# A change to a kernel

A Trainium2 kernel in raw Bass. Each change is traced through the code before it is run; then its result is given, and at the end why.

## The inputs

The reference program's inputs, by name, type and shape:

~~~text
x: float32 [4, 128, 512]
ctx_512: float32 [4, 2048, 256]
L0_xattn_Wq: float32 [512, 512]
L0_xattn_bq: float32 [512]
L0_xattn_Wk: float32 [256, 512]
L0_xattn_bk: float32 [512]
L0_xattn_Wv: float32 [256, 512]
L0_xattn_bv: float32 [512]
L0_attn_D: float32 [512]
L0_attn_Lambda_re: float32 [64]
L0_attn_Lambda_im: float32 [64]
L0_attn_log_dt: float32 [512]
L0_attn_W_re: float32 [512, 64]
L0_attn_W_im: float32 [512, 64]
L0_ffn_w_gate: float32 [512, 8]
L0_ffn_b_gate: float32 [8]
L0_ffn_W1: float32 [8, 512, 2048]
L0_ffn_b1: float32 [8, 2048]
L0_ffn_W2: float32 [8, 2048, 512]
L0_ffn_b2: float32 [8, 512]
~~~

## The kernel

This version passes the check below. Parts that the changes do not touch are left out, as marked.

~~~python
from contextlib import ExitStack
import concourse.bass as bass
from concourse import mybir
F32 = mybir.dt.float32
F32R = mybir.dt.float32r
I32 = mybir.dt.int32
U32 = mybir.dt.uint32
ALU = mybir.AluOpType
ACT = mybir.ActivationFunctionType
AX = mybir.AxisListType.X
P = 128
NB, LQ, D = 4, 128, 512
LK, DC = 2048, 256
NS = 64
NE, DM = 8, 2048
DCH, CCH, MCH = D // P, DC // P, DM // P
KCH = LK // P
NQ = 4
KPQ = KCH // NQ
AH, BL = 16, 8
HG = P // AH
CT = 4
TW = P // CT
MAXW = NE + (NB * LQ - NE) // TW
META = MAXW + 2
RING = 10
HALVES = [(p, h) for p in (0, 2, 1, 3, 4, 5, 7, 6, 8, 9, 10) for h in range(2)]
NSLOT = len(HALVES) + 1
UNITS = 8
HN = 1024 // CT
HC = HN // P
EPS = 1e-5
NO_TOKEN = 1024
ROUND = 1.5 * 2.0 ** 23
TWO_PI = 6.283185307179586
TABLES = {}
_at = 0
for _name, _n in (("ident", P), ("ones", P), ("cos_f", P), ("sin_f", P), ("cos_t", P), ("sin_t", P),
                  ("pick", P + BL - 1), ("own", HG), ("token", NB), ("earlier", P), ("iota", P), ("blocks", NB), ("rank_e", NE),
                  ("before_e", (NE + 1) * NE)):
    TABLES[_name] = (_at, _at + _n)
    _at += _n
TABLE_COLS = _at
COLS = 149
K1 = 16
WK = DC + 4
S_BANK = [0, 1, 2, 3]
T0, T1, T2, O_BANK = 4, 5, 6, 7
H_BANK, Y_BANK, PART_BANK = (1, 2), 0, (7, 5, 6)
SUMS = CT - 1
FILLS = [(S_BANK[d], ("wqk", d)) for d in range(DCH)]
FILLS += [((T0, T1, T2, O_BANK)[b], ("xnT", b)) for b in range(NB)] + [(S_BANK[3], ("bias",))]
FILLS += [(S_BANK[c], ("q", c)) for c in range(CCH)] + [(O_BANK, ("qb", 0))]
FILLS += [(S_BANK[j], ("s", 0, j)) for j in range(NQ)] + [(T0, ("qb", 1))]
for _b in range(NB - 1):
    for _j in range(NQ):
        FILLS += [((T1, T2)[_j % 2], ("pT", _b, _j)), (S_BANK[_j], ("s", _b + 1, _j))]
    FILLS.append((O_BANK, ("pv", _b)))
    if _b:
        FILLS += [(T0, ("anT", _b - 1)), (T0, ("av", _b - 1))]
FILLS += [(T1, ("pT", 3, 0)), (T2, ("pT", 3, 1)), (T0, ("anT", 2)), (T1, ("pT", 3, 2)), (O_BANK, ("pv", 3)),
          (T2, ("pT", 3, 3)), (T0, ("av", 2)), (T0, ("anT", 3)), (T0, ("av", 3))]
FILLS += [((*S_BANK, T1, T2)[_f % 6], ("k1", _f)) for _f in range(K1)]
FILLS += [(T1, ("uc", 0)), (T2, ("us", 0)), (T0, ("k2",)), (S_BANK[2], ("uc", 1)), (S_BANK[3], ("us", 1)),
          (S_BANK[0], ("k3", 0)), (S_BANK[1], ("k3", 1)), (O_BANK, ("uc", 2)), (T0, ("us", 2)), (S_BANK[0], ("y", 0)),
          (T1, ("uc", 3)), (T2, ("us", 3)), (S_BANK[1], ("y", 1)), (S_BANK[2], ("x2T", 0)), (S_BANK[3], ("y", 2)),
          (S_BANK[2], ("lg", 0)), (O_BANK, ("x2T", 1)), (T0, ("y", 3)), (O_BANK, ("lg", 1)), (T1, ("x2T", 2)),
          (T1, ("lg", 2)), (T2, ("x2T", 3)), (T2, ("lg", 3)), (S_BANK[0], ("route",)), (T0, ("hotT",)),
          *(((T1, T2, O_BANK, T0)[b], ("b2", b)) for b in range(NB))]
FILLS += [(S_BANK[c], ("xs", c)) for c in range(DCH)] + [(O_BANK, ("meta",))]
FILL_NO = {}
FILL_COUNT = [0] * 8
for _bank, _what in FILLS:
    FILL_COUNT[_bank] += 1
    FILL_NO[_what] = (_bank, FILL_COUNT[_bank])
def perceiver_layer(nc, x, ctx, ctx_turned, wq_t, wkb_t, bkq, wv, bv, log_dt, w_ri, lam, d_skip,
                    w_gate, b_gate, w1, b1, w2, b2, times, tables, out):
    sends_ahead = nc.dram_tensor("sends_ahead", (3, NB), F32, kind="Internal").ap()
    with ExitStack() as stack:
        def sb(name, shape, dt=F32):
            return stack.enter_context(nc.sbuf_tensor(name, shape, dt))
        def sem(name):
            return stack.enter_context(nc.semaphore(name))
        bank = stack.enter_context(nc.psum_tensor("bank", [P, 8, 512], F32))
        def next_at():
            return -(-nc.sbuf_base // 32) * 32
        ring_at = next_at()
        ring = sb("ring", [P, RING, 4096])
        x_ext = sb("x_ext", [P, NB, D + 2])
        x_sb = x_ext[:, :, 0:D]
        work_at = next_at()
        work = sb("work", [P, 4096])
# ... lines 93 to 104 left out
        def table(name):
            lo, hi = TABLES[name]
            return tab[:, lo:hi]
# ... lines 108 to 128 left out
        def by_heads(v):
            return v.rearrange("p a h -> p (a h)").rearrange("p (g n) -> p g n", n=4 * HG)
        a_mags = [by_heads(v) for v in (u_sb, b_tab[:, 0:4, :], b_tab[:, 4:8, :], b_tab[:, 0:4, :])]
        def heads(v):
            return v.rearrange("p (g h) -> p g h", h=HG)
        def steps_of(first, last):
            return slice(HG * first, HG * last)
        wk_at = 4 * D - DCH * WK
        wk_sb = late[:, wk_at:4 * D].rearrange("p (e c) -> p e c", e=DCH)
        spectra = [[half[:, i * D:(i + 1) * D] for i in range(4)] for half in (work[:, 2048:4096], probs)]
        xn2_t = wri[:, 1, :].rearrange("p (c n) -> p c n", c=DCH)
        wv_sb = hbuf[:].rearrange("p (c n) -> p c n", c=CCH)
# ... lines 141 to 144 left out
        xw = small[:, NE * MCH:NE * MCH + DCH * TW].rearrange("p (c n) -> p c n", c=DCH)
        y_pair = nc.alloc_sbuf_tensor_at("y_pair", [P, 4608], F32, offset=hbuf_at)
        y_out = [y_pair[0:TW, 512 + 3584 * i:1024 + 3584 * i] for i in range(2)]
        y_sum = tab[0:TW, P:P + D]
        meta_prob = small[:, 256:256 + META]
        meta_token = small[0:TW, 256 + META:256 + 2 * META].bitcast(U32)
        b2_sb, hot_t = wri[:, 0, :], kfreq[:, 0, 0:P]
        h_t = [hbuf[:, i * HN:(i + 1) * HN] for i in range(2)]
# ... lines 153 to 161 left out
        def col(n):
            _next[0] += n
            assert _next[0] <= COLS
            return cols[:, _next[0] - n:_next[0]]
        lam_c, decay, times_c = col(2), col(1), col(AH + BL + 3)
        step_l, phase_c = times_c[:, 0:AH + BL], times_c[:, AH + BL:]
        step_mag, step_ph = col(AH + BL), step_l
        bn6, mv = col(6), col(2 * NB)
        rstd, var_eps, m_half = col(NB), col(NB), col(NB)
# ... lines 171 to 177 left out
        spare = row_stats
        out_token = lam_c[0:TW, :].bitcast(U32)
        prob_now = col(1)
        logits = tab[:, TABLES["pick"][0]:TABLES["pick"][0] + NB * NE].rearrange("p (b e) -> p b e", e=NE)
        rt0 = TABLES["cos_f"][0]
        def route(i, n):
            return tab[:, rt0 + i:rt0 + i + n]
# ... lines 185 to 206 left out
        def spread(at, n):
            return hbuf[:, at:at + NB * n].rearrange("p (b n) -> p b n", b=NB)
# ... lines 209 to 215 left out
        d_sb = kfreq[0:1, 1, :]
        filled = [sem(f"bank{k}_filled") for k in range(8)]
        drained = [sem(f"bank{k}_drained") for k in range(8)]
        place_loaded = [sem(f"place{k}_loaded") for k in range(NSLOT)]
        ctx_loaded = [sem(f"ctx{k}_loaded") for k in range(4)]
# ... lines 221 to 229 left out
        dve_step = sem("dve_step")
# ... lines 231 to 248 left out
        xw_ready = sem("xw_ready")
        stages_done = sem("stages_done")
        h_turned = [sem(f"h{s}_turned") for s in range(2)]
        h_biased = [sem(f"h{s}_biased") for s in range(2)]
        h_relu = [sem(f"h{s}_relu") for s in range(2)]
        prob_set = sem("prob_set")
        y_part_ready, y_summed = sem("y_part_ready"), sem("y_summed")
        send_turn, rows_sent = sem("send_turn"), [sem(f"rows{i}_sent") for i in range(2)]
        rows_written, prob_ready = sem("rows_written"), sem("prob_ready")
        def weight_room(j):
            if j % NSLOT == len(HALVES):
                return x_ext[:].rearrange("p b n -> p (b n)")[:, 0:2048]
            p, h = HALVES[j % NSLOT]
            place = ring[:, p, :] if p < RING else work[:]
            return place[:, h * 2048:(h + 1) * 2048]
        def weight_loaded(eng, j):
            eng.wait_ge(place_loaded[j % NSLOT], 16 * (j // NSLOT + 1))
        def after_fill(eng, what):
            b, n = FILL_NO[what]
            eng.wait_ge(filled[b], n)
        def after_read(eng, what):
            b, n = FILL_NO[what]
            eng.wait_ge(drained[b], n)
        def may_fill(eng, what):
            b, n = FILL_NO[what]
            if n > 1:
                eng.wait_ge(drained[b], n - 1)
            return bank[:, b, :]
        def did_fill(ins, what):
            ins.then_inc(filled[FILL_NO[what][0]], 1)
        def may_read(eng, what):
            after_fill(eng, what)
            return bank[:, FILL_NO[what][0], :]
        def did_read(ins, what):
            ins.then_inc(drained[FILL_NO[what][0]], 1)
        def sorted_tokens(eng, c, copy):
            src = may_read(eng, ("xs", c))
            did_read(copy(xs_t[:, c, 0:NB * P], src), ("xs", c))
        def window_row(offset, i):
            return nc.s_assert_within(offset + i * TW, 0, NB * P,
                                      skip_runtime_bounds_check_because="windows cover only the tokens there are")
        def first_layer(e, s, k):
            return weight_room(UNITS * e + 2 * s + k).rearrange("p (d m) -> p d m", d=2)
        def second_layer(e, s, c):
            return weight_room(UNITS * e + 4 + 2 * s + c).rearrange("p (j n) -> p j n", j=CT)
        block = stack.enter_context(nc.Block())
        @block.sync
        def _(sp):
            sp.dma_start(dt_sb, log_dt.partition_broadcast(P)).then_inc(params_loaded, 16)
            sp.dma_start(wk_sb, wkb_t).then_inc(qk_loaded, 16)
            def load_wq(d):
                sp.dma_start(wq_sb[:, d, :, :], wq_t[d]).then_inc(wq_loaded[d], 16)
            def load_x(b):
                sp.dma_start(x_sb[:, b, :], x[b * P:(b + 1) * P, :]).then_inc(x_loaded[b], 16)
# ... lines 303 to 311 left out
            def load_turned(b):
                sp.dma_start(ctx_t[b], ctx_turned[b].rearrange("(c p) n -> p c n", p=P)) \
                    .then_inc(ctx_loaded[2 * (b % 2)], 16)
            def load_context(b):
                sp.dma_start(ring[:, 2 * (b % 2) + 1, :], ctx[b].rearrange("(p k) c -> p (k c)", p=P)) \
                    .then_inc(ctx_loaded[2 * (b % 2) + 1], 16)
# ... lines 318 to 333 left out
            def load_unit(j):
                e, u = divmod(j, UNITS)
                src = w1[e, u] if u < 4 else w2[e, u - 4]
                dst = weight_room(j)
                sp.dma_start(dst, src).then_inc(place_loaded[j % NSLOT], 16)
# ... lines 339 to 357 left out
            last = [sp.value_load(win_i[0:1, e + 1:e + 2], min_val=0, max_val=MAXW) for e in range(NE)]
            for j in range(NSLOT, NE * UNITS):
                e, u = divmod(j - NSLOT, UNITS)
                sp.wait_ge(stages_done, UNITS * last[e] + u + 1)
                weight_loaded(sp, j - NSLOT)
                load_unit(j)
        @block.scalar
        def _(act):
            act.dma_start(lam_c, lam).then_inc(params_loaded, 16)
            act.dma_start(times_c, times).then_inc(params_loaded, 16)
            act.dma_start(bkq_sb, bkq.rearrange("(e p) k -> p e k", p=P)).then_inc(bkq_loaded, 16)
            act.dma_start(wg_sb[:], w_gate.rearrange("(c p) e -> p c e", p=P)).then_inc(gate_loaded, 16)
            act.dma_start(bg_sb[:], b_gate.partition_broadcast(P)).then_inc(gate_loaded, 16)
            act.wait_ge(params_loaded, 48)
            act.activation(decay, lam_c[:, 0:1], ACT.Exp).then_inc(dt_ready, 1)
            act.activation(dt_sb, dt_sb, ACT.Exp).then_inc(dt_ready, 1)
            act.wait_ge(dt_ready, 2)
            act.wait_ge(step_ph_ready, 1)
            def turns(first, last):
                for i in range(first, last):
                    if i < AH:
                        dst, shift = a_tab[:, :, steps_of(i, i + 1)], phase_c[:, 0:1]
                    else:
                        dst, shift = heads(b_sin1[:, i - AH, :]), phase_c[:, 1:2]
                    ins = act.activation(dst, heads(dt_sb), ACT.Identity, scale=step_ph[:, i:i + 1], bias=shift)
                    if i % 2:
                        ins.then_inc(turns_ready, 1)
            def a_sines(i):
                act.wait_ge(a_phase_ready, 2 * i + 2)
                sines = a_tab[:, :, steps_of(max(4 * i, 1), 4 * i + 4)]
                act.activation(sines, sines, ACT.Sin, scale=-TWO_PI).then_inc(a_sin_ready, 1)
            def b_sines(i):
                act.wait_ge(b_turned_ready, 2 * i + 2)
                sines = b_sin1[:, max(4 * i, 1):4 * i + 4, :]
                act.activation(sines, sines, ACT.Sin, scale=-TWO_PI).then_inc(b_sin_ready, 1)
                act.wait_ge(half_ready, 2)
                sines = b_sin2[:, max(4 * i, 1):4 * i + 4, :]
                act.activation(sines, sines, ACT.Sin, scale=-TWO_PI, bias=quarter).then_inc(b_sin_ready, 1)
            def weights_copy(d):
                src = may_read(act, ("wqk", d))
                act.activation(wqk[:, d, :], src[:, 0:DC], ACT.Identity)
                did_read(act.activation(wqb[:, d:d + 1], src[:, DC:DC + 1], ACT.Identity), ("wqk", d))
            def turned_rows(b):
                src = may_read(act, ("xnT", b))
                did_read(act.activation(xn1_t[:, :, b * P:(b + 1) * P], src.rearrange("p (c n) -> p c n", c=DCH),
                                        ACT.Identity), ("xnT", b))
            turns(1, AH)
            for d in range(DCH):
                weights_copy(d)
            turned_rows(1)
            turned_rows(3)
            src = may_read(act, ("bias",))
            did_read(act.activation(qbias, src[:, 0:3], ACT.Identity), ("bias",))
            a_sines(0)
            after_read(act, ("bias",))
            src = may_read(act, ("q", 0))
            did_read(act.activation(q_t[:, 0, :], src, ACT.Identity, bias=qbias[:, 0:1]), ("q", 0))
            turns(AH + 1, AH + BL // 2)
            a_sines(1)
            a_sines(2)
            turns(AH + BL // 2, AH + BL)
            a_sines(3)
            def softmax_exp(b, j):
                if j == 0:
                    act.wait_ge(rmax_ready, b + 1)
                if b > 0:
                    after_fill(act, ("pT", b - 1, j))
                src = may_read(act, ("s", b, j))
                did_read(act.activation(probs[:, j * 512:(j + 1) * 512], src, ACT.Exp,
                                        bias=nbias[:, b:b + 1], accum_out=rsum[:, NQ * b + j:NQ * b + j + 1]),
                         ("s", b, j))
            def turned_gate_rows(b):
                src = may_read(act, ("x2T", b))
                if b > 0:
                    after_fill(act, ("lg", b - 1))
                did_read(act.activation(xn2_t, src.rearrange("p (c n) -> p c n", c=DCH), ACT.Identity), ("x2T", b))
            def a_magnitudes(first, last):
                act.wait_ge(step_mag_ready, 1)
                for step in range(first, last):
                    i = step // 4
                    if step == 12:
                        act.wait_ge(a_mags_used, 2)
                    k = step % 4
                    ins = act.activation(a_mags[i][:, :, steps_of(k, k + 1)], heads(dt_sb), ACT.Exp,
                                         scale=step_mag[:, step:step + 1])
                    if step % 4 == 3:
                        ins.then_inc(a_mags_ready, 1)
            def b_magnitudes(first, last):
                act.wait_ge(a_mags_used, 3 if first >= 4 else 4)
                for k in range(first, last):
                    if k == 0:
                        act.wait_ge(wri_loaded, 16)
                        act.activation(b_tab[0:NS, 0, :], wri[0:NS, 0, :], ACT.Identity)
                        ins = act.activation(b_tab[NS:P, 0, :], wri[NS:P, 1, :], ACT.Identity, scale=-1.0)
                    else:
                        ins = act.activation(b_tab[:, k, :], dt_sb, ACT.Exp, scale=step_mag[:, AH + k:AH + k + 1])
                    if k % 4 == 3:
                        ins.then_inc(b_mags_ready, 1)
            def turned_probs(b, j):
                src = may_read(act, ("pT", b, j))
                if b > 0:
                    after_fill(act, ("pv", b - 1))
                did_read(act.activation(probs_t[:, KPQ * j:KPQ * j + KPQ, :],
                                        src.rearrange("p (k n) -> p k n", k=KPQ), ACT.Identity),
                         ("pT", b, j))
            softmax_exp(0, 0)
# ... lines 464 to 506 left out
            act.wait_ge(b_phase_ready, BL // 2)
            act.activation(pick_r[:], table("pick"), ACT.Identity).then_inc(pick_ready, 1)
            after_fill(act, ("pv", 3))
            for q in range(K1 // 2):
                for f in (2 * q, 2 * q + 1):
                    after_read(act, ("k1", f))
                n = D * 2 // K1
                act.activation(k_hi[:, :, n * q:n * (q + 1)], k_parts[:, :, n * q:n * (q + 1)], ACT.Identity) \
                    .then_inc(k_hi_ready, 1)
            src = may_read(act, ("k3", 1))
            did_read(act.activation(kfreq[:, 1, :], src, ACT.Identity), ("k3", 1))
            def rows_high(b):
                act.wait_ge(xn2_ready, b + 1)
                act.activation(xn2_hi[b], xn2[:, b, :], ACT.Identity).then_inc(xn2_hi_ready, 1)
            for b in range(NB):
                turned_gate_rows(b)
                rows_high(b)
            after_fill(act, ("k3", 1))
            act.dma_start(b1_sb, b1).then_inc(bias_loaded, 16)
            act.wait_ge(lsub_ready, 1)
            act.activation(lexp, lsub, ACT.Exp).then_inc(lexp_ready, 1)
            src = may_read(act, ("hotT",))
            did_read(act.activation(hot_t, src[:, 0:P], ACT.Identity), ("hotT",))
            act.wait_ge(windows_ready, 2)
            bounds = [act.value_load(win_i[0:1, e:e + 1], min_val=0, max_val=MAXW) for e in range(2)]
            offset = act.value_load(off_i[0:1, 0:1], min_val=0, max_val=NB * P)
            for c in range(0, DCH, 2):
                sorted_tokens(act, c, lambda dst, src: act.activation(dst, src, ACT.Identity))
            def output_moved(w, k):
                act.wait_ge(stages_done, UNITS * w + UNITS)
                act.wait_ge(prob_set, w + 1)
                act.wait_ge(y_summed, SUMS * w + (SUMS if k == 1 else k))
                act.wait_ge(drained[PART_BANK[k - 1]], FILL_COUNT[PART_BANK[k - 1]])
                rows = slice(k * TW, (k + 1) * TW)
                act.activation(y_sum if k == 1 else bank[0:TW, PART_BANK[k - 1], :], bank[rows, Y_BANK, :], ACT.Identity, scale=prob_now[rows]) \
                    .then_inc(y_part_ready, 1)
            def hidden_relu(e, w, s):
                for c in range(HC):
                    act.wait_ge(h_biased[s], HC * w + c + 1)
                    here = h_t[s][:, c * P:(c + 1) * P]
                    act.activation(here, here, ACT.Relu).then_inc(h_relu[s], 1)
            act.wait_ge(bias_loaded, 16)
            for c in range(DCH):
                after_read(act, ("xs", c))
            act.wait_ge(pad_ready, 1)
            for e in range(NE):
                if e > 0:
                    bounds.append(act.value_load(win_i[0:1, e + 1:e + 2], min_val=0, max_val=MAXW))
                    offset = act.value_load(off_i[0:1, e:e + 1], min_val=0, max_val=NB * P)
                with act.If(bounds[e] < bounds[e + 1]):
                    with act.Fori(bounds[e], bounds[e + 1]) as w:
                        first_row = window_row(offset, w - bounds[e])
                        act.wait_ge(stages_done, UNITS * w + 4)
                        act.activation(xw, xs_t[:, :, bass.ds(first_row, TW)], ACT.Identity).then_inc(xw_ready, 1)
                        output_moved(w, 1)
                        output_moved(w, 2)
                        output_moved(w, 3)
                        hidden_relu(e, w, 0)
                        hidden_relu(e, w, 1)
            for k in range(1, CT):
                output_moved(bounds[NE], k)
        @block.vector
        def _(dve):
            steps = [0]
            def link(ins):
                steps[0] += 1
                ins.then_inc(dve_step, 1)
                dve.wait_ge(dve_step, steps[0])
            dve.memset(m_half, -0.5).then_inc(half_ready, 1)
            dve.memset(quarter, TWO_PI / 4).then_inc(half_ready, 1)
            dve.wait_ge(dt_ready, 2)
            dve.tensor_scalar(step_mag, step_l, decay, -1.0, ALU.mult, ALU.mult).then_inc(step_mag_ready, 1)
            dve.tensor_scalar(step_ph, step_l, lam_c[:, 1:2], 1.0 / TWO_PI, ALU.mult, ALU.mult) \
                .then_inc(step_ph_ready, 1)
            def phases(turns, whole, n, ready):
                dve.wait_ge(turns_ready, n)
                if n > 1:
                    dve.wait_ge(*((a_phase_ready, n - 1) if n <= AH // 2 + 1 else (b_phase_ready, n - AH // 2 - 1)))
                link(dve.tensor_scalar(whole, turns, ROUND, ROUND, ALU.add, ALU.subtract))
                dve.tensor_tensor(turns, whole, turns, ALU.subtract).then_inc(ready, 1)
            def a_phases(i):
                first, last = max(2 * i, 1), 2 * i + 2
                phases(a_tab[:, :, steps_of(first, last)], by_group[:, :, steps_of(0, last - first)], i + 1, a_phase_ready)
            def b_phases(i):
                first, last = max(2 * i, 1), 2 * i + 2
                phases(b_sin1[:, first:last, :], round_v[:, 0:last - first, :], AH // 2 + i + 1, b_phase_ready)
            def b_turned(i):
                dve.wait_ge(b_phase_ready, i + 1)
                here = b_sin1[:, max(2 * i, 1):2 * i + 2, :]
                dve.scalar_tensor_tensor(out=b_sin2[:, max(2 * i, 1):2 * i + 2, :], in0=here, scalar=-0.25, in1=here,
                                         op0=ALU.is_lt, op1=ALU.add).then_inc(b_turned_ready, 1)
            norms = [0]
            def norm_stats(tiles):
                first = max(norms[0] - 1, 0) % NB
                norms[0] += 1
                for i, t in enumerate(tiles, first):
                    if norms[0] == 1:
                        dve.wait_ge(x_loaded[t], 16)
                    link(dve.bn_stats(bn6, x_sb[:, t, :]))
                    link(dve.bn_aggr(mv[:, 2 * i:2 * i + 2], bn6))
                var = mv.rearrange("p (t k) -> p t k", k=2)[:, first:first + len(tiles), 1:2]
                dve.tensor_scalar(var_eps[:, first:first + len(tiles)].unsqueeze(2), var, EPS, None, ALU.add) \
                    .then_inc(var_ready, 1)
                return norms[0], first
            def normalized(which, tiles, dst, ready):
                number, first = which
                dve.wait_ge(rstd_ready, number)
                for i, t in enumerate(tiles):
                    k = first + i
                    ins = dve.tensor_scalar(dst[i], x_sb[:, t, :], mv[:, 2 * k:2 * k + 1], rstd[:, k:k + 1],
                                            ALU.subtract, ALU.mult)
                    ins.then_inc(ready, 1)
            a_phases(0)
            which = norm_stats(range(NB))
            dve.wait_ge(bkq_loaded, 16)
            link(dve.tensor_tensor(bkq_prod, bkq_sb[:, :, 0], bkq_sb[:, :, 1], ALU.mult))
            dve.tensor_reduce(bkq_sum, bkq_prod, AX, ALU.add).then_inc(bkq_ready, 1)
            a_phases(1)
# ... lines 625 to 641 left out
            def quarter_max(b, j):
                src = may_read(dve, ("s", b, j))
                return dve.tensor_reduce(qmax[:, NQ * b + j:NQ * b + j + 1], src, AX, ALU.max)
            def row_bias(b):
                link(dve.tensor_reduce(rmax, qmax[:, NQ * b:NQ * b + NQ], AX, ALU.max))
                link(dve.tensor_tensor(rmax_q, rmax, q_bk[:, b:b + 1], ALU.add))
                dve.tensor_tensor(nbias[:, b:b + 1], q_bk[:, b:b + 1], rmax_q, ALU.subtract).then_inc(rmax_ready, 1)
            def a_table(i):
                dve.wait_ge(a_mags_ready, i + 1)
                dve.wait_ge(a_sin_ready, i + 1)
                first = 1 if i == 0 else 0
                rows = a_tab[:, :, steps_of(4 * i + first, 4 * i + 4)]
                dve.tensor_tensor(rows, rows, a_mags[i][:, :, steps_of(first, 4)], ALU.mult).then_inc(a_mags_used, 1)
            def fine(i):
                return slice(max(4 * i, 1), 4 * i + 4)
            def b_weighted(i, k):
                sines = (b_sin1, b_sin2)[k][:, fine(i), :]
                dve.wait_ge(wri_loaded, 16)
                dve.wait_ge(b_sin_ready, 2 * i + k + 1)
                return dve.tensor_tensor(sines, sines, wri[:, k, :].unsqueeze(1).to_broadcast([P, sines.shape[1], D]),
                                         ALU.mult)
            def b_sum(i):
                rows = fine(i)
                return dve.tensor_tensor(b_sin1[:, rows, :], b_sin1[:, rows, :], b_sin2[:, rows, :], ALU.add)
            def b_table(i):
                rows = fine(i)
                dve.wait_ge(b_mags_ready, 2 - i)
                dve.tensor_tensor(b_tab[:, rows, :], b_tab[:, rows, :], b_sin1[:, rows, :], ALU.mult) \
                    .then_inc(b_tab_ready, 1)
            def kernel_part(f):
                own = table("own").unsqueeze(1).unsqueeze(1).to_broadcast([P, 4, BL, HG])
                src = may_read(dve, ("k1", f)).rearrange("p (g b two h) -> p g b two h", g=4, b=BL, two=2)
                g, two = 4 * (f // 2), f % 2
                if f == 0:
                    dve.wait_ge(b_tab_ready, 2)
                dst = k_parts.rearrange("p b (g two h) -> p g b two h", two=2, h=HG)[:, g:g + 4, :, two, :]
                did_read(dve.tensor_tensor(dst, src[:, :, :, two, :], own, ALU.mult), ("k1", f))
            def part_heads(q):
                n = D * 2 // K1
                return slice(n * q, n * (q + 1))
            def part_low(q):
                dve.wait_ge(k_hi_ready, q + 1)
                heads_q = part_heads(q)
                dve.tensor_tensor(k_lo[:, :, heads_q], k_parts[:, :, heads_q], k_hi[:, :, heads_q], ALU.subtract) \
                    .then_inc(k_lo_ready, 1)
            def kernel_in_time():
                src = may_read(dve, ("k2",))
                did_read(dve.tensor_copy(k_time, src), ("k2",))
            def kernel_in_frequency():
                src = may_read(dve, ("k3", 0))
                did_read(dve.tensor_copy(kfreq[:, 0, :], src), ("k3", 0))
            def attention_out(b):
                src = may_read(dve, ("pv", b))
                link(dve.tensor_reduce(rtot, rsum[:, NQ * b:NQ * b + NQ], AX, ALU.add))
                link(dve.reciprocal(rtot, rtot))
                if b == 0:
                    after_fill(dve, ("qb", 1))
                did_read(dve.tensor_scalar(an, src[:, 0:DC], rtot, None, ALU.mult), ("pv", b))
            def values_turned(b):
                src = may_read(dve, ("anT", b))
                did_read(dve.tensor_copy(an_t, src[:, 0:DC].rearrange("p (c n) -> p c n", c=CCH)), ("anT", b))
            def values_added(b):
                dve.wait_ge(bias_added_to[b], 16)
                src = may_read(dve, ("av", b))
                did_read(dve.tensor_tensor(x_sb[:, b, :], src, x_sb[:, b, :], ALU.add), ("av", b))
                after_read(dve, ("av", b))
                return norm_stats([b])
            def values_normalized(b, which):
                normalized(which, [b], [u_sb[:, b, :]], u_ready)
            def freq_reads(b):
                uc, us = may_read(dve, ("uc", b)), may_read(dve, ("us", b))
                kc, ks = kfreq[:, 0, :], kfreq[:, 1, :]
                cos1, cos2, sin1, sin2 = spectra[b % 2]
                if b == 0:
                    after_read(dve, ("k3", 0))
                    after_read(dve, ("k3", 1))
                dve.tensor_tensor(cos1, uc, kc, ALU.mult)
                did_read(dve.tensor_tensor(sin2, uc, ks, ALU.mult), ("uc", b))
                dve.scalar_tensor_tensor(out=cos2, in0=us, scalar=-1.0, in1=ks, op0=ALU.mult, op1=ALU.mult)
                did_read(dve.tensor_tensor(sin1, us, kc, ALU.mult), ("us", b))
            def time_reads(b):
                src = may_read(dve, ("y", b))
                did_read(dve.tensor_tensor(x_sb[:, b, :], src, x_sb[:, b, :], ALU.add), ("y", b))
                after_read(dve, ("y", b))
                return norm_stats([b])
            def time_normalized(b, which):
                normalized(which, [b], [xn2[:, b, :]], xn2_ready)
            def gate_reads(b):
                dve.wait_ge(gate_loaded, 32)
                src = may_read(dve, ("lg", b))
                did_read(dve.tensor_tensor(logits[:, b, :], src[:, 0:NE], bg_sb[:], ALU.add), ("lg", b))
# ... lines 733 to 824 left out
            def rows_low(b):
                dve.wait_ge(xn2_hi_ready, b + 1)
                dve.wait_ge(xn2_ready, b + 1)
                dve.tensor_tensor(xn2_lo[b], xn2[:, b, :], xn2_hi[b], ALU.subtract).then_inc(xn2_lo_ready, 1)
# ... lines 829 to 838 left out
            def per_e(v):
                return v.unsqueeze(2).to_broadcast([P, NB, NE])
            after_read(dve, ("lg", 3))
            link(dve.tensor_reduce(lmax, logits, AX, ALU.max))
            link(dve.tensor_tensor(first, logits, per_e(lmax), ALU.is_equal))
            link(dve.tensor_tensor(first, first, table("rank_e").unsqueeze(1).to_broadcast([P, NB, NE]), ALU.mult))
            link(dve.tensor_reduce(fmax, first, AX, ALU.max))
            dve.tensor_tensor(hot, first, per_e(fmax), ALU.is_equal).then_inc(hot_ready, 1)
# ... lines 847 to 855 left out
            before = table("before_e").rearrange("p (e f) -> p e f", f=NE)
            link(dve.tensor_tensor(cum_prod, before, counts.unsqueeze(1).to_broadcast([P, NE + 1, NE]), ALU.mult))
            link(dve.tensor_reduce(off9, cum_prod, AX, ALU.add))
            dve.tensor_scalar(nwin, counts, TW / 2 - 0.5, 1.0 / TW, ALU.add, ALU.mult)
            after_read(dve, ("route",))
            link(dve.tensor_tensor(slot_e, slot_e, off9[:, 0:NE].unsqueeze(1).to_broadcast([P, NB, NE]), ALU.add))
            link(dve.tensor_tensor(slot_e, slot_e, hot, ALU.mult))
            link(dve.tensor_reduce(slot, slot_e, AX, ALU.add))
            link(dve.tensor_tensor(slot_k, slot.unsqueeze(2).to_broadcast([P, NB, NB]),
# ... lines 865 to 871 left out
            link(dve.tensor_scalar(nwin, nwin, ROUND, None, ALU.subtract))
            link(dve.tensor_tensor(cum_prod, before, nwin.unsqueeze(1).to_broadcast([P, NE + 1, NE]), ALU.mult))
            link(dve.tensor_reduce(cum9, cum_prod, AX, ALU.add))
            dve.tensor_copy(win_i, cum9).then_inc(windows_ready, 1)
            dve.tensor_copy(off_i, off9[:, 0:NE]).then_inc(windows_ready, 1)
            dve.memset(spare[:, 0:1], 0.0).then_inc(stages_done, UNITS)
            dve.memset(spare[:, 1:2], 0.0).then_inc(y_summed, SUMS)
            dve.wait_ge(lexp_ready, 1)
            link(dve.tensor_reduce(psum_e, lexp, AX, ALU.add))
            dve.reciprocal(prob, psum_e).then_inc(prob_ready, 1)
            def per_w(v):
                return v.unsqueeze(2).to_broadcast([P, NB, META])
            link(dve.scalar_tensor_tensor(out=cum9[:, 0:NE], in0=cum9[:, 0:NE], scalar=TW, in1=off9[:, 0:NE],
                                          op0=ALU.mult, op1=ALU.subtract))
            link(dve.tensor_tensor(ahead_e, hot, cum9[:, 0:NE].unsqueeze(1).to_broadcast([P, NB, NE]), ALU.mult))
            link(dve.tensor_reduce(ahead, ahead_e, AX, ALU.add))
            link(dve.scalar_tensor_tensor(out=ahead, in0=ahead, scalar=TW, in1=slot, op0=ALU.add, op1=ALU.add))
            link(dve.scalar_tensor_tensor(out=from_window,
                                          in0=table("iota")[:, 0:META].unsqueeze(1).to_broadcast([P, NB, META]),
                                          scalar=-float(TW), in1=per_w(ahead), op0=ALU.mult, op1=ALU.add))
            link(dve.tensor_scalar(in_window, from_window, float(TW), None, ALU.is_lt))
            link(dve.scalar_tensor_tensor(out=in_window, in0=from_window, scalar=0.0, in1=in_window,
                                          op0=ALU.is_ge, op1=ALU.mult))
            link(dve.tensor_tensor(row_in, in_window, from_window, ALU.mult))
            link(dve.tensor_reduce(row_of, row_in, AX, ALU.add))
            dve.tensor_tensor(row_hot.rearrange("p b (j n) -> p b j n", j=CT),
                              table("iota")[:, 0:TW].unsqueeze(1).unsqueeze(1).to_broadcast([P, NB, CT, TW]),
                              row_of.unsqueeze(2).unsqueeze(2).to_broadcast([P, NB, CT, TW]), ALU.is_equal).then_inc(meta_ready, 1)
            dve.wait_ge(prob_ready, 1)
            dve.tensor_tensor(pairs[:, :, 0, :], in_window, per_w(prob), ALU.mult).then_inc(meta_ready, 1)
            dve.tensor_tensor(pairs[:, :, 1, :], in_window, per_w(table("token")), ALU.mult).then_inc(meta_ready, 1)
            after_fill(dve, ("b2", NB - 1))
            dve.memset(xs_t[:, :, NB * P:NB * P + TW], 0.0).then_inc(pad_ready, 1)
            dve.wait_ge(windows_ready, 2)
            bounds = [dve.value_load(win_i[0:1, e:e + 1], min_val=0, max_val=MAXW) for e in range(2)]
            def output_bias(b):
                src = may_read(dve, ("b2", b))
                did_read(dve.scalar_tensor_tensor(out=x_sb[:, b, :], in0=src, scalar=x_ext[:, b, D:D + 1], in1=x_sb[:, b, :],
                                                  op0=ALU.mult, op1=ALU.add), ("b2", b))
            output_bias(2)
            sorted_tokens(dve, 1, dve.tensor_copy)
# ... lines 913 to 917 left out
            dve.tensor_copy(meta_prob, src[:, 0:META])
            did_read(dve.tensor_scalar(meta_token, src[0:TW, META:2 * META], float(NO_TOKEN), None, ALU.add),
                     ("meta",))
            dve.wait_ge(bias_loaded, 16)
            after_read(dve, ("xs", 0))
            after_read(dve, ("meta",))
            def hidden_turned(e, w, s):
                for c in range(HC):
                    dve.wait_ge(stages_done, UNITS * w + UNITS + 2 * s + 2)
                    dve.transpose(h_t[s][:, c * P:(c + 1) * P], bank[:, H_BANK[s], c * P:(c + 1) * P]) \
                        .then_inc(h_turned[s], 1)
                    dve.wait_ge(h_turned[s], HC * w + c + 1)
                    here = h_t[s][:, c * P:(c + 1) * P].rearrange("p (q n) -> p q n", q=CT)
                    bias = b1_sb[:, e, 8 * s + CT * c:8 * s + CT * c + CT].unsqueeze(2)
                    dve.tensor_tensor(here, here, bias.to_broadcast([P, CT, TW]), ALU.add).then_inc(h_biased[s], 1)
            def prob_taken(w):
                dve.tensor_copy(prob_now, meta_prob[:, bass.ds(w, 1)]).then_inc(prob_set, 1)
            def output_summed(w, k):
                dve.wait_ge(y_summed, SUMS * w + SUMS + k)
                if k == 0:
                    dve.wait_ge(prob_set, w + 1)
                if k == SUMS - 1:
                    dve.wait_ge(rows_sent[0], 16 * (w // 2) + 16)
                    dve.wait_ge(rows_sent[1], 16 * ((w + 1) // 2) + 16)
                    dve.tensor_copy(out_token[:, bass.ds(w % 2, 1)], meta_token[:, bass.ds(w, 1)])
                dve.wait_ge(y_part_ready, SUMS * w + k + 1)
                if k == 0:
                    ins = dve.scalar_tensor_tensor(out=y_sum, in0=bank[0:TW, Y_BANK, :], scalar=prob_now[0:TW], in1=y_sum,
                                                   op0=ALU.mult, op1=ALU.add)
                else:
                    dst = y_pair[0:TW, bass.ds(3584 * (w % 2) + 512, 512)] if k == SUMS - 1 else y_sum
                    ins = dve.tensor_tensor(dst, bank[0:TW, PART_BANK[k], :], y_sum, ALU.add)
                ins.then_inc(y_summed, 1)
            for e in range(NE):
                if e > 0:
                    bounds.append(dve.value_load(win_i[0:1, e + 1:e + 2], min_val=0, max_val=MAXW))
                with dve.If(bounds[e] < bounds[e + 1]):
                    with dve.Fori(bounds[e], bounds[e + 1]) as w:
                        prob_taken(w)
                        output_summed(w, 0)
                        hidden_turned(e, w, 0)
                        output_summed(w, 1)
                        hidden_turned(e, w, 1)
                        output_summed(w, 2)
            prob_taken(bounds[NE])
            for k in range(SUMS):
                output_summed(bounds[NE], k)
            beyond = bounds[NE] + 1
            dve.wait_ge(rows_sent[0], 16 * (beyond // 2) + 16)
            dve.wait_ge(rows_sent[1], 16 * ((beyond + 1) // 2) + 16)
            dve.tensor_copy(out_token[:, bass.ds(beyond % 2, 1)], meta_token[:, bass.ds(beyond, 1)]).then_inc(y_summed, SUMS)
        @block.gpsimd
        def _(pool):
            def inverse_root(k):
                tiles = slice(0, NB) if k == 1 else slice((k - 2) % NB, (k - 2) % NB + 1)
                pool.wait_ge(var_ready, k)
                pool.tensor_tensor(rstd[:, tiles], var_eps[:, tiles], m_half[:, tiles], ALU.pow) \
                    .then_inc(rstd_ready, 1)
            pool.memset(a_tab[0:NS, :, steps_of(0, 1)], 1.0).then_inc(coarse_start, 1)
            pool.memset(a_tab[NS:P, :, steps_of(0, 1)], 0.0).then_inc(coarse_start, 1)
            pool.wait_ge(coarse_start, 2)
            pool.wait_ge(half_ready, 1)
            inverse_root(1)
            for i in range(3):
                pool.dma_start(sends_ahead[i:i + 1, :], m_half[0:1, :]).then_inc(rows_sent[(i + 1) // 2], 16)
            for b in range(NB):
                pool.wait_ge(xn1_ready, b + 1)
                pool.dma_start(x_sb[:, b, :], bv.partition_broadcast(P), accum_op=ALU.add).then_inc(bias_added_to[b], 16)
            for k in range(1, 2 * NB + 1):
                inverse_root(k + 1)
            pool.wait_ge(rows_written, 16 * NB)
            pool.wait_ge(windows_ready, 2)
            windows = pool.value_load(win_i[0:1, NE:NE + 1], min_val=0, max_val=MAXW)
            pool.tensor_tensor(rstd, m_half, m_half, ALU.mult).then_inc(send_turn, 1)
            with pool.Fori(0, (windows + 2) // 2) as i:
                for k in range(2):
                    pool.wait_ge(y_summed, SUMS * (2 * i + k) + 2 * SUMS)
                    pool.wait_ge(send_turn, 2 * i + k + 1)
                    pool.tensor_tensor(rstd, m_half, m_half, ALU.mult).then_inc(send_turn, 1)
                    pool.indirect_dma_start(out, bass.IndirectOffsetOnAxis(ap=out_token[:, k:k + 1], axis=0), y_out[k],
                                            None, bounds_check=NB * LQ - 1, oob_is_err=False, compute_op=ALU.add) \
                        .then_inc(rows_sent[k], 16)
            for i in range(2):
                pool.wait_ge(rows_sent[i], 16 * ((windows + 2) // 2) + 16 + 16 * i)
        @block.tensor
        def _(pe):
            def col_slice(c):
                return slice(c * P, (c + 1) * P)
            def keep_warm(n, row):
                for _ in range(n):
                    pe.matmul(bank[:, S_BANK[1], 0:row.shape[1]], row[:, 0:P], row, start=True, stop=True)
            pe.wait_ge(qk_loaded, 16)
            for d in range(DCH):
# ... lines 1011 to 1040 left out
            def key_bias(k, batches):
                dst = may_fill(pe, ("qb", k))
                for b in batches:
                    for d in range(DCH):
                        ins = pe.matmul(dst[:, b:b + 1], xn1_t[:, d, col_slice(b)], wqb[:, d:d + 1],
                                        start=d == 0, stop=d == DCH - 1)
                did_fill(ins, ("qb", k))
            key_bias(0, (0,))
            def scores(b, j):
                dst = may_fill(pe, ("s", b, j))
                if j == 0:
                    pe.wait_ge(ctx_loaded[2 * (b % 2)], 16 * (b // 2 + 1))
                for c in range(CCH):
                    if b == 0 and j == 0:
                        after_read(pe, ("q", c))
                    ins = pe.matmul(dst, q_t[:, c, col_slice(b)], ctx_t[b][:, c, 512 * j:512 * (j + 1)],
                                    start=c == 0, stop=c == CCH - 1)
                did_fill(ins, ("s", b, j))
            def turn_probs(b, j):
                after_read(pe, ("s", b, j))
                dst = may_fill(pe, ("pT", b, j))
                for k in range(KPQ):
                    ins = pe.transpose(dst[:, col_slice(k)], probs[:, col_slice(KPQ * j + k)], ident)
                did_fill(ins, ("pT", b, j))
            def probs_context(b, quarters=range(NQ)):
                for j in quarters:
                    if j == 0:
                        may_fill(pe, ("pv", b))
                        pe.wait_ge(ctx_loaded[2 * (b % 2) + 1], 16 * (b // 2 + 1))
                    dst = bank[:, O_BANK, 0:DC]
                    after_read(pe, ("pT", b, j))
                    for k in range(KPQ * j, KPQ * j + KPQ):
                        ins = pe.matmul(dst, probs_t[:, k, :], ctx_sb[b][:, k, :], start=k == 0, stop=k == KCH - 1)
                    if j == NQ - 1:
                        did_fill(ins, ("pv", b))
            def kernel_products(f):
                dst = may_fill(pe, ("k1", f))
                for i in range(4):
                    wide = 4 * (f // 2) + i
                    ins = pe.matmul(dst[:, i * P:(i + 1) * P], a_tab[:, 2 * wide + f % 2, :],
                                    b_tab[:, :, 2 * HG * wide:2 * HG * (wide + 1)], start=True, stop=True)
                did_fill(ins, ("k1", f))
            def kernel_in_time():
# ... lines 1084 to 1087 left out
                pe.wait_ge(k_hi_ready, K1 // 2)
                for half in (k_hi, k_lo):
                    if half is k_lo:
                        pe.wait_ge(k_lo_ready, K1 // 2)
                    for i in range(BL):
                        ins = pe.matmul(dst, pick_r[:, BL - 1 - i:BL - 1 - i + P], half[:, i, :],
                                        start=False, stop=half is k_lo and i == BL - 1)
                did_fill(ins, ("k2",))
            def kernel_in_frequency():
                after_read(pe, ("k2",))
                for i in range(2):
                    dst = may_fill(pe, ("k3", i))
                    did_fill(pe.matmul(dst, table(("cos_f", "sin_f")[i]), k_time, start=True, stop=True), ("k3", i))
            def turn_values(b):
                dst = may_fill(pe, ("anT", b))
                after_read(pe, ("pv", b))
                for c in range(CCH):
                    ins = pe.transpose(dst[:, col_slice(c)], an[:, col_slice(c)], ident)
                did_fill(ins, ("anT", b))
            def values(b):
                dst = may_fill(pe, ("av", b))
                pe.wait_ge(wv_loaded, 16)
                after_read(pe, ("anT", b))
                for c in range(CCH):
                    ins = pe.matmul(dst, an_t[:, c, :], wv_sb[:, c, :], start=c == 0, stop=c == CCH - 1)
                did_fill(ins, ("av", b))
            def to_frequency(b):
                pe.wait_ge(u_ready, b + 1)
                for what, name in ((("uc", b), "cos_f"), (("us", b), "sin_f")):
                    dst = may_fill(pe, what)
                    did_fill(pe.matmul(dst, table(name), u_sb[:, b, :], start=True, stop=True), what)
            def to_time(b):
                after_read(pe, ("uc", b))
                after_read(pe, ("us", b))
                dst = may_fill(pe, ("y", b))
                cos1, cos2, sin1, sin2 = spectra[b % 2]
                pe.matmul(dst, table("cos_t"), cos1, start=True, stop=False)
                pe.matmul(dst, table("cos_t"), cos2, start=False, stop=False)
                pe.matmul(dst, table("sin_t"), sin1, start=False, stop=False)
                did_fill(pe.matmul(dst, table("sin_t"), sin2, start=False, stop=True), ("y", b))
            def turn_gate_rows(b):
                pe.wait_ge(xn2_ready, b + 1)
                dst = may_fill(pe, ("x2T", b))
                for c in range(DCH):
                    ins = pe.transpose(dst[:, col_slice(c)], xn2[:, b, col_slice(c)], ident)
                did_fill(ins, ("x2T", b))
            def gate(b):
                dst = may_fill(pe, ("lg", b))
                pe.wait_ge(gate_loaded, 32)
                after_read(pe, ("x2T", b))
                for c in range(DCH):
                    ins = pe.matmul(dst[:, 0:NE], xn2_t[:, c, :], wg_sb[:, c, :], start=c == 0, stop=c == DCH - 1)
                did_fill(ins, ("lg", b))
# ... lines 1141 to 1205 left out
            for b in range(NB):
                dst = may_fill(pe, ("b2", b))
                rows = slice(b * TW, b * TW + NE)
                did_fill(pe.matmul(dst, hot_t[rows, :], b2_sb[rows, :], start=True, stop=True), ("b2", b))
            keep_warm(2, tab[:, 0:2 * P])
            def sorting(c, batches):
                for b in batches:
                    dst = may_fill(pe, ("xs", c)) if b == 0 else bank[:, S_BANK[c], :]
                    pe.wait_ge(onehot_ready, b + 1)
                    pe.wait_ge(xn2_lo_ready, b + 1)
                    pe.matmul(dst, xn2_hi[b][:, col_slice(c)], onehot[:, b, :], start=b == 0, stop=False)
                    ins = pe.matmul(dst, xn2_lo[b][:, col_slice(c)], onehot[:, b, :], start=False, stop=b == NB - 1)
                if b == NB - 1:
                    did_fill(ins, ("xs", c))
# ... lines 1220 to 1234 left out
            def hidden(e, w, s, k):
                weight_loaded(pe, UNITS * e + 2 * s + k)
                if s == 0 and k == 0:
                    pe.wait_ge(xw_ready, w + 1)
                for d in (2 * k, 2 * k + 1):
                    for j in range(CT):
                        ins = pe.matmul(bank[j * TW:(j + 1) * TW, H_BANK[s], 0:HN], xw[:, d, :],
                                        first_layer(e, s, k)[:, d % 2, j * HN:(j + 1) * HN],
                                        start=d == 0, stop=d == DCH - 1)
                ins.then_inc(stages_done, 1)
            def output(e, w, s, c):
                pe.wait_ge(h_relu[s], HC * w + c + 1)
                weight_loaded(pe, UNITS * e + 4 + 2 * s + c)
                if s == 0 and c == 0:
                    pe.wait_ge(y_summed, SUMS * w + SUMS + 1)
                    pe.wait_ge(y_part_ready, (CT - 1) * w + CT - 1)
                for j in range(CT):
                    ins = pe.matmul(bank[j * TW:(j + 1) * TW, Y_BANK, :], h_t[s][:, (CT * c + j) * TW:(CT * c + j + 1) * TW], second_layer(e, s, c)[:, j, :],
                                    start=s == 0 and c == 0, stop=s == 1 and c == HC - 1)
                ins.then_inc(stages_done, 1)
            for b in (Y_BANK, *H_BANK):
                pe.wait_ge(drained[b], FILL_COUNT[b])
            for e in range(NE):
                with pe.If(bounds[e] < bounds[e + 1]):
# ... lines 1259 to 1270 left out
    def put(name, value):
        lo, hi = TABLES[name]
        t[:, lo:hi] = value
# ... lines 1274 to 1290 left out
def time_tables():
    import numpy as np
    p = np.arange(P)
    times = np.tile(np.concatenate([BL * np.arange(AH), np.arange(BL)]), (P, 1))
    turns = np.where(p[:, None] < NS, [[0.25, 0.25, 0.5]], [[0.0, 0.5, 0.75]])
    return np.concatenate([times, turns], 1).astype(np.float32)
def kernel(**inputs):
# ... lines 1298 to 1328 left out
    args = [nc.dram_tensor(k, v.shape, mybir.dt.from_np(v.dtype), kind="ExternalInput").ap()
            for k, v in arrays.items()]
    out = nc.dram_tensor("out", (NB * LQ, D), F32, kind="ExternalOutput").ap()
# ... lines 1332 to 1335 left out
~~~

## The check

Each version is built for the chip and then run in the instruction-level simulator with its race detector on. The run must end, and the outputs must be finite and agree with the reference within bounds. A version can fail by a data race, a semaphore race, a deadlock, NaN or inf, wrong values, a read of memory that it has not written, or a refusal by the build. The simulator fills memory that was never written with NaN and refuses most reads of bytes that still belong to an earlier tile.

## Change 1, to the kernel above

~~~diff
--- before.py
+++ after.py
@@ -401,11 +401,16 @@
                 src = may_read(act, ("xnT", b))
                 did_read(act.activation(xn1_t[:, :, b * P:(b + 1) * P], src.rearrange("p (c n) -> p c n", c=DCH),
                                         ACT.Identity), ("xnT", b))
-            turns(1, AH)
-            for d in range(DCH):
-                weights_copy(d)
+            turns(1, 6)
+            weights_copy(0)
+            weights_copy(1)
+            turns(6, 8)
+            weights_copy(2)
+            turns(8, 9)
+            weights_copy(3)
             turned_rows(1)
             turned_rows(3)
+            turns(9, AH)
             src = may_read(act, ("bias",))
             did_read(act.activation(qbias, src[:, 0:3], ACT.Identity), ("bias",))
             a_sines(0)
@@ -563,8 +568,15 @@
                         output_moved(w, 3)
                         hidden_relu(e, w, 0)
                         hidden_relu(e, w, 1)
-            for k in range(1, CT):
-                output_moved(bounds[NE], k)
+            act.wait_ge(stages_done, UNITS * bounds[NE] + UNITS)
+            act.wait_ge(prob_set, bounds[NE] + 1)
+            act.wait_ge(y_summed, SUMS * bounds[NE] + SUMS)
+            for half in (slice(0, D // 2), slice(D // 2, D)):
+                for k in range(1, CT):
+                    rows = slice(k * TW, (k + 1) * TW)
+                    dst = y_sum if k == 1 else bank[0:TW, PART_BANK[k - 1], :]
+                    act.activation(dst[:, half], bank[rows, Y_BANK, half], ACT.Identity, scale=prob_now[rows]) \
+                        .then_inc(y_part_ready, 1)
         @block.vector
         def _(dve):
             steps = [0]
@@ -960,8 +972,19 @@
                         hidden_turned(e, w, 1)
                         output_summed(w, 2)
             prob_taken(bounds[NE])
-            for k in range(SUMS):
-                output_summed(bounds[NE], k)
+            dve.wait_ge(rows_sent[0], 16 * (bounds[NE] // 2) + 16)
+            dve.wait_ge(rows_sent[1], 16 * ((bounds[NE] + 1) // 2) + 16)
+            dve.tensor_copy(out_token[:, bass.ds(bounds[NE] % 2, 1)], meta_token[:, bass.ds(bounds[NE], 1)])
+            dve.wait_ge(prob_set, bounds[NE] + 1)
+            for i, half in enumerate((slice(0, D // 2), slice(D // 2, D))):
+                dve.wait_ge(y_part_ready, SUMS * bounds[NE] + SUMS * i + 1)
+                link(dve.scalar_tensor_tensor(out=y_sum[:, half], in0=bank[0:TW, Y_BANK, half], scalar=prob_now[0:TW],
+                                              in1=y_sum[:, half], op0=ALU.mult, op1=ALU.add))
+                dve.wait_ge(y_part_ready, SUMS * bounds[NE] + SUMS * i + 2)
+                link(dve.tensor_tensor(y_sum[:, half], bank[0:TW, PART_BANK[1], half], y_sum[:, half], ALU.add))
+                dve.wait_ge(y_part_ready, SUMS * bounds[NE] + SUMS * i + 3)
+                dve.tensor_tensor(y_pair[0:TW, bass.ds(3584 * (bounds[NE] % 2) + 512 + half.start, D // 2)],
+                                  bank[0:TW, PART_BANK[2], half], y_sum[:, half], ALU.add).then_inc(y_summed, i + 1)
             beyond = bounds[NE] + 1
             dve.wait_ge(rows_sent[0], 16 * (beyond // 2) + 16)
             dve.wait_ge(rows_sent[1], 16 * ((beyond + 1) // 2) + 16)
~~~

### Trace

1. The diff, hunk by hunk.
- Hunk 1 (ACT): `turns(1, AH)` is cut into (1,6), (6,8), (8,9), (9,16) and interleaved with `weights_copy(0..3)` and `turned_rows(1)`, `turned_rows(3)`. Touches `a_tab`, `turns_ready`, `filled`/`drained` of banks 0-3, 5, 7.
- Hunk 2 (ACT tail): three `output_moved(W, k)` calls, W = `bounds[NE]`, become three waits and six half-width activations. Touches Y_BANK 0, `y_sum`, `PART_BANK[1]` = 5, `PART_BANK[2]` = 6, `y_part_ready`, `y_summed`.
- Hunk 3 (DVE tail): three `output_summed(W, k)` calls become two halves of three operations. Touches banks 0, 5, 6, `y_sum`, `y_pair`, `out_token`, `y_summed` (+1, then +2), `dve_step`.

2. Hunk 1, counts. `turns_ready` rises at odd i: 1,3,5 | 7 | none for i=8 | 9,11,13,15. That is 8 increments in the old order. `phases` waits `turns_ready >= n` with n = i+1, and a_phases(i) covers steps 2i, 2i+1 (a_phases(0) step 1 only). Count n still comes from step 2n-1.

3. Hunk 1, a cycle? `turns(9, AH)` now comes after `turned_rows(3)`, which waits for the fill of ("xnT", 3). That fill needs normalized rows from DVE. If DVE ran `a_phases(4)` (`turns_ready >= 5`, from i=9) before that normalization, ACT, DVE and PE would wait in a ring. The printed DVE order is `a_phases(0)`, `norm_stats`, `a_phases(1)`, needing counts 1 and 2, both given by `turns(1, 6)`. The position of a_phases(2..7) is in left-out lines 625 to 641 and the PE side in lines 1011 to 1040; the printed lines show no cycle.

4. Passing tail, who holds bank 0 and when. W = `bounds[NE]`. `y_summed` starts at 3 from `memset(...).then_inc(y_summed, SUMS)`. Each `output_summed` adds 1, so trip w begins at 3w+3.
- ACT k=1 waits `y_summed >= 3w+3`, reads bank 0 partitions 32:64, writes `y_sum`, and `y_part_ready` becomes 3w+1.
- DVE k=0 waits `y_part_ready >= 3w+1` and reads bank 0 partitions 0:32. ACT k=2 and k=3 read partitions 64:96 and 96:128.
- The Trainium skill, "PSUM — Partial Sum Buffer", states that two engines may use different 32-partition quadrants of one bank together. On bank 0 the two engines always use different quadrants, since TW = 32.

5. Passing tail, banks 5 and 6. ACT k=2 writes `bank[0:TW, 5, :]` whole and signals 3w+2. DVE k=1 waits for 3w+2 and reads it. ACT does not touch bank 5 again until trip w+1, k=2. There it waits `y_summed >= 3(w+1)+2 = 3w+5`, which DVE k=1 of trip w raises (3w+3, +1, +1). For bank 6, k=3 of trip w+1 waits 3w+6, raised by DVE k=2. Each bank and quadrant therefore passes from one engine to the other by a semaphore.

6. New ACT tail with W = 9 as an example. Waits: `stages_done >= 80`, `prob_set >= 10`, `y_summed >= 30`. The value 30 is reached by `output_summed(8, 2)`, so all earlier DVE reads of `y_sum` and banks 5, 6 are complete. Six activations follow with no wait between them:
- a1: `y_sum[:, 0:256]`, count 28
- a2: bank 5, partitions 0:32, columns 0:256, count 29
- a3: bank 6, columns 0:256, count 30
- a4: `y_sum[:, 256:512]`, count 31
- a5: bank 5, partitions 0:32, columns 256:512, count 32
- a6: bank 6, columns 256:512, count 33

The dropped `drained[PART_BANK[k - 1]]` waits repeat waits made in every loop trip. The dropped wait for 3W+k is weaker than 3W+3.

7. New DVE tail. For i=0 the waits are 28, 29, 30; for i=1 they are 31, 32, 33. Each matches its producer in step 6, so every read follows the write of the same bytes. `y_summed` ends at 30+1+2 = 33, as before, and the final copy adds 3.

8. Is bank 5 handed over between engines? DVE i=0, second operation: `tensor_tensor(y_sum[:, half], bank[0:TW, PART_BANK[1], half], ...)` reads bank 5, quadrant 0, columns 0:256, after count 29 and its `link`. ACT a5 writes bank 5, quadrant 0, columns 256:512. ACT has no wait on `dve_step` or `y_summed` after the first three waits. DVE's wait for count 29 covers a2, not a5. No semaphore relates a5 to this read in either direction.

9. Do disjoint columns help? A [P, 8, 512] fp32 tensor has 2 KiB per index of dim 1, so both halves lie in one bank. The Trainium skill, "PSUM — Partial Sum Buffer", states that a different address in the same bank and quadrant still collides, for a ScalarE write against a VectorE read too, and that the guard must be by bank and quadrant. The pair in step 8 is an unordered bank conflict. It also overlaps in practice: DVE's first operation starts after a1, so its second falls near a4 and a5.

10. Bank 6 repeats it. DVE i=0, third operation reads `bank[0:TW, 6, 0:256]` after count 30. ACT a6 writes `bank[0:TW, 6, 256:512]` and gives count 33, with no wait on that read. This tail runs once for every value of W, so both pairs exist on every run.

11. Bank 0 in the new tail. DVE reads partitions 0:32, ACT reads 32:128. Different quadrants, as in step 4. DVE's read follows PE through ACT's `stages_done` wait and count 28.

12. `y_sum` and `y_pair`. The halves are disjoint SBUF columns, and `link` orders DVE's chain within a half. The third operation of i=0 only reads columns 0:256, which i=1 does not write. `y_pair` columns 3584·(W%2)+512+{0, 256}, width 256, cover `y_out[W % 2]` exactly (W=9: 4096 to 4608). Both `rows_sent` waits are kept ahead of these writes.

13. Pool. For index W it waits `y_summed >= 3W+6 = 33`, reached only after both halves. The `out_token` copy carries no increment of its own, also before the change, but now linked instructions follow it before the increment. The intermediate value 31 is waited on by no one; 32 is skipped and no tail wait names it.

14. `link` outside the `Fori`: `steps` is a static count, and no `link` is printed inside the loops, so `dve_step` values stay right. Operands are legal: one PSUM input per DVE instruction, fp32 writes to PSUM.

15. Weighing. Counts, shapes and values hold, and a deadlock in hunk 1 is not shown by the printed lines. The unordered ACT write and DVE read on bank 5, quadrant 0, then the same on bank 6, exist on every schedule. The forecast is a data race reported as a PSUM bank conflict in the tail, first on bank 5.

Verdict before the run: it fails with a data race (chance of passing: 22 in 100).

### Result

The version failed with a data race.

~~~text
PsumBankConflict: PSUM bank conflict (core 0): DVE READ(bank) and the earlier Activation WRITE(bank) both use PSUM bank 5, partitions 0-31, and nothing orders them: the earlier instruction is Activation instruction #285 and engine DVE is only synchronized with Activation instructions through #282.
Prior Instruction I-1385 : ACT Activation out=[dt.float32@bank_set+2816:[[4096, 32], [1, 256]]] in=[dt.float32@bank_set+262400:[[4096, 32], [1, 256]], 0, dt.float32@cols_set+9680:[[149, 32], [1, 1]], 0] func=ActivationFunctionType.Identity  update:S[y_part_ready]++1
Current Instruction I-2881 : DVE TensorTensor wait:S[y_part_ready]>=R[DVE_tmp_2878] out=[dt.float32@tab_set+128:[[1255, 32], [1, 256]]] in=[dt.float32@bank_set+2560:[[4096, 32], [1, 256]], dt.float32@tab_set+128:[[1255, 32], [1, 256]]] op=AluOpType.add  update:S[dve_step]++1
~~~

## Trying a fix

Step 8 found this fault and step 10 its twin. The earlier WRITE is a5, at element 2816 (bank 5, column 256); the READ, at 2560, is DVE's second operation of i=0. Synchronization through #282 is a2, three Activation instructions before #285.

~~~diff
--- before.py
+++ after.py
@@ -575,5 +575,5 @@
                 for k in range(1, CT):
                     rows = slice(k * TW, (k + 1) * TW)
-                    dst = y_sum if k == 1 else bank[0:TW, PART_BANK[k - 1], :]
+                    dst = y_sum if k == 1 else bank[0:TW, PART_BANK[k - 1] if half.start == 0 else H_BANK[k - 2], :]
                     act.activation(dst[:, half], bank[rows, Y_BANK, half], ACT.Identity, scale=prob_now[rows]) \
                         .then_inc(y_part_ready, 1)
@@ -982,8 +982,8 @@
                                               in1=y_sum[:, half], op0=ALU.mult, op1=ALU.add))
                 dve.wait_ge(y_part_ready, SUMS * bounds[NE] + SUMS * i + 2)
-                link(dve.tensor_tensor(y_sum[:, half], bank[0:TW, PART_BANK[1], half], y_sum[:, half], ALU.add))
+                link(dve.tensor_tensor(y_sum[:, half], bank[0:TW, (PART_BANK[1], H_BANK[0])[i], half], y_sum[:, half], ALU.add))
                 dve.wait_ge(y_part_ready, SUMS * bounds[NE] + SUMS * i + 3)
                 dve.tensor_tensor(y_pair[0:TW, bass.ds(3584 * (bounds[NE] % 2) + 512 + half.start, D // 2)],
-                                  bank[0:TW, PART_BANK[2], half], y_sum[:, half], ALU.add).then_inc(y_summed, i + 1)
+                                  bank[0:TW, (PART_BANK[2], H_BANK[1])[i], half], y_sum[:, half], ALU.add).then_inc(y_summed, i + 1)
             beyond = bounds[NE] + 1
             dve.wait_ge(rows_sent[0], 16 * (beyond // 2) + 16)
~~~

The second half moves through banks 1 and 2, so a5 and a6 leave banks 5 and 6 to DVE. The wait for `stages_done` 8W+8 follows the last hidden matmuls, and `y_summed` 3W+3 follows DVE's last transposes, so both banks are free. Counts 32 and 33 still guard the new reads. No semaphore count changes. Left over are hunk 1's order against left-out lines and likely absent late PE writes to bank 1; neither weighs much. Chance of passing: 87 in 100.

The patched version passed the check.

The run confirms that moving the second half's k=2 and k=3 results to banks 1 and 2 removes the reported conflict, and bank 6's twin with it. The patch cures the fault, adds no wait and gives up no overlap; it only occupies quadrant 0 of two more banks. The forecast's "likely absent late PE writes to bank 1" guessed at left-out lines. Hunk 1 was not tested alone, and the patched version was not run on a chip.

## Why change 1 failed

The rule that decides the case comes from the Trainium skill, "PSUM — Partial Sum Buffer": two engines must be ordered per bank and 32-partition quadrant, even on disjoint columns. Before the change, ACT wrote each part bank whole, once a trip, and `output_moved` waited on `y_summed` for DVE's previous read before the next write.

On a chip, by the same page, an overlap in time raises `PSUM_COLLISION` and can corrupt the read (not run).

The trace in hindsight. Steps 8 and 9 decided it. Step 6 is false in one case: "The dropped wait for 3W+k is weaker than 3W+3" holds for k=2, but for k=3 the two are equal, 30 at W=9. Step 9's "falls near a4 and a5" was a guess about timing. Step 3 rested on left-out lines; the run reached the tail and the patched version keeps that reordering, so no cycle arose in the simulator. The bank 6 pair of step 10 was not reported, and the patched version does not have it.

To carry over. When a hand-off through PSUM between two engines is split into column parts so that the two overlap, check each bank and quadrant: the writer's next part needs another bank, another quadrant, or a semaphore that orders it against the read of the previous part.
